# A change to a kernel

A Trainium2 kernel in raw Bass. Each change is traced through the code before it is run; then its result is given, and at the end why.

## The inputs

The reference program's inputs, by name, type and shape:

~~~text
L0_attn_hidden_states: float32 [8, 256, 512]
L0_attn_qkv_w: float32 [12288, 512]
L0_attn_out_w: float32 [512, 4096]
L0_attn_gate_w: float32 [4096, 512]
L0_attn_norm_w: float32 [4096]
L0_ffn_router_w: float32 [512, 16]
L0_ffn_router_b: float32 [16]
L0_ffn_router_bias: float32 [16]
L0_ffn_ew1: float32 [16, 512, 128]
L0_ffn_eb1: float32 [16, 128]
L0_ffn_ew2: float32 [16, 512, 128]
L0_ffn_eb2: float32 [16, 128]
L0_ffn_ew3: float32 [16, 128, 512]
L0_ffn_eb3: float32 [16, 512]
L0_ffn_sw1: float32 [512, 256]
L0_ffn_sb1: float32 [256]
L0_ffn_sw2: float32 [512, 256]
L0_ffn_sb2: float32 [256]
L0_ffn_sw3: float32 [256, 512]
L0_ffn_sb3: float32 [512]
L1_attn_Wqkv: float32 [512, 384]
L1_attn_bqkv: float32 [384]
L1_attn_Wo: float32 [128, 512]
L1_attn_bo: float32 [512]
L1_ffn_A: float32 [64, 16, 512]
L1_ffn_B: float32 [64, 512, 16]
L1_ffn_Wr: float32 [64, 512]
~~~

## The kernel

This version passes the check below. Parts that the changes do not touch are left out, as marked.

~~~python
import math
from contextlib import ExitStack
import numpy as np
import concourse.bass as bass
from concourse import mybir
F32 = mybir.dt.float32
F32R = mybir.dt.float32r
I32 = mybir.dt.int32
ALU = mybir.AluOpType
ACT = mybir.ActivationFunctionType
AX_X = mybir.AxisListType.X
P = 128
B, S, D = 8, 256, 512
T = B * S
NT = T // P
KC = D // P
GT = 512
NG = T // GT
TPG = GT // P
EPS = 1e-5
H, DH = 32, 128
NP_ = H // 2
SEC = KC * P
# ... lines 24 to 28 left out
E, INTER, GROUPS = 16, 128, 4
K1, RANK = 64, 16
NR = K1 * RANK // P
NEG = -3.0e38
L_R = 3 * SEC
L_O = L_R + KC * K1
L_A = L_O + D
L_B = L_A + NR * SEC
L_USED = L_B + NR * D
SLOT_T = 256
# ... lines 39 to 50 stand in the diff
NTHR = T // SLOT_T
C_TRI, C_ONES, C_EARLY, C_THR, C_TILE = 0, P, 2 * P, 2 * P + E * E, 2 * P + E * E + NTHR
C_ALL = C_TILE + NTILES
class Chain:
    def __init__(self, eng, sem, n=0):
        self.eng, self.sem, self.n = eng, sem, n
    def link(self, ins):
        self.n += 1
        ins.then_inc(self.sem, 1)
        self.eng.wait_ge(self.sem, self.n)
# ... lines 61 to 72 left out
        ins = pe.matmul(out, wl, mh, start=False, stop=stop and i == n - 1, skip_group_check=True)
    return ins
def two_layers(nc, x, w_pairs, o_pairs, decay, norm_w, router_w, router_rows, route_consts, token_ids, zeros, shared_w,
               shared_o, shared_b, ex, b3, l1_w, b_qkv, b_o, sel, ident_in, out):
    x_tiles = x.rearrange("b (s p) d -> (b s) p d", p=P)
    out_tiles = out.rearrange("b (s p) d -> (b s) p d", p=P)
# ... lines 79 to 81 left out
    y_slots = nc.dram_tensor("y_slots", (SLOTS, D), F32, kind="Internal").ap()
    with ExitStack() as top:
        ident = top.enter_context(nc.sbuf_tensor("ident", [P, P], F32))
        acc_at = nc.sbuf_base
        acc = top.enter_context(nc.sbuf_tensor("acc", [P, NT, D], F32))
        slot_of = top.enter_context(nc.sbuf_tensor("slot_of", [P, CHOSEN, NT], I32))
        gate_of = top.enter_context(nc.sbuf_tensor("gate_of", [P, CHOSEN, NT], F32))
        expert_of = top.enter_context(nc.sbuf_tensor("expert_of", [P, NTILES], I32))
        token_at = top.enter_context(nc.sbuf_tensor("token_at", [P, SLOTS // P], I32))
        table_in = top.enter_context(nc.semaphore("token_table_in"))
# ... lines 92 to 100 stand in the diff
                      ident, acc, acc_at, slot_of, gate_of, expert_of, token_at, table_in, experts_in, layer_one_in)
class Routing:
    def __init__(self, logits, rows, consts, work, small, sem):
# ... lines 104 to 114 left out
        self.dma_side, self.v_shift, self.a_exp = sem("dma_side"), sem("v_shift"), sem("a_exp")
        self.v_side = sem("v_side")
    def exponentials(self, a):
        a.wait_ge(self.v_shift, 1)
        a.activation(self.lg, self.lg, ACT.Exp).then_inc(self.a_exp, 1)
# ... lines 120 to 256 left out
WBLK = 2 * P
WSEC = 7 * WBLK
RAW = 2 * SEC
HT = T // 2
HTILES = HT // P
UNITS = NP_
# ... lines 263 to 319 left out
        return 1 if self.front else 2 if self.first or what in ("g", "v") else 3
# ... lines 321 to 326 left out
def attention(nc, ctx, x_tiles, xn_dram, x1_dram, token_slots, w_pairs, o_pairs, decay, norm_w, router_w,
# ... lines 328 to 330 left out
    def sb(name, shape, dt=F32):
        return ctx.enter_context(nc.sbuf_tensor(name, shape, dt))
    def sem(name):
        return ctx.enter_context(nc.semaphore(name))
    xh_at = -(-nc.sbuf_base // 32) * 32
    xh = sb("xh", [P, 8, 2, GT], F32R)
    xl_at = nc.sbuf_base
    xl_b = sb("xl", [P, 4, 2, GT], F32R)
# ... lines 339 to 358 left out
    vt = sb("vt", [P, HTILES, 2 * DH])
# ... lines 360 to 389 left out
    def xl(b):
# ... lines 391 to 393 left out
    def piece(place, i):
        return slice(place * WSEC + i * GT, place * WSEC + min((i + 1) * GT, WSEC))
# ... lines 396 to 413 left out
    class Blocks:
# ... lines 415 to 425 left out
        def transpose(self, pe, n):
            i, k = self.item(n)
            if n >= len(self.banks):
                pe.wait_ge(x_v_xl, 16 * self.m + n - len(self.banks) + 1)
            if n >= 8 and k == 0:
                pe.wait_ge(x_sum, 4 * self.m + n // 2 - 3)
            for t in range(TPG):
                ins = pe.transpose(self.bank(n)[:, t * P:(t + 1) * P], self.at[i][:, t, k * P:(k + 1) * P], ident[:])
            ins.then_inc(x_pe_xt, 1)
        def high(self, a, n):
# ... lines 436 to 438 left out
        def low(self, v, n):
# ... lines 440 to 442 left out
        def sums(self, eng):
            at, done, n = self.at, x_sum, 4 * self.m
# ... lines 445 to 452 left out
        def route(self, pe, t, bank):
            pe.wait_ge(x_v_xl, 16 * self.m + 16)
            parts = [(rwh[:, k, :], rwl[:, k, :], xh[:, (k // 2) * 2 + t, k % 2, :], xl((k // 2) * 2 + t)[:, k % 2, :])
# ... lines 456 to 510 left out
    with ExitStack() as inner:
        ps = [inner.enter_context(nc.psum_tensor(f"bank{i}", [P, GT], F32)) for i in range(8)]
# ... lines 513 to 526 left out
        gates = logits[:].rearrange("p (t e) -> p t e", e=E + 1)
        dma_w, dma_o, dma_d = [sem(f"dma_w{i}") for i in range(4)], sem("dma_o"), sem("dma_d")
        dma_x = [sem(f"dma_again{i}") for i in range(2)]
        pe_p, pe_s, pe_av, pe_out, pe_sums = (sem(n) for n in ("pe_p", "pe_s", "pe_av", "pe_out", "pe_sums"))
        a_c, a_sq, a_yh, a_root2, w_hi = (sem(n) for n in ("a_c", "a_sq", "a_yh", "a_root2", "w_hi"))
        a_s, v_s = sem("a_s"), sem("v_s")
        v_c, v_mask, v_y, v_yl, v_acc, v_sh, v_var2, v_fin, v_chain, v_nw = (
# ... lines 534 to 539 left out
        def bring(sp, r, what, src):
            place = r.place(what)
            to = w_in[:, place * WSEC:place * WSEC + RAW]
            if what == "g":
                to = to.rearrange("q (t c) -> q t c", t=2)
            sp.dma_start(to, src).then_inc(dma_w[place], 16)
        def bring_values(sp, r, k):
            place = r.place(f"v{k}")
            for t in range(2):
                at = place * WSEC + t * 2 * WBLK
                to = w_in[:, at:at + 2 * WBLK].rearrange("q (f c) -> q f c", f=2)
# ... lines 551 to 645 left out
        def half(h):
# ... lines 647 to 705 left out
            def sync(sp):
                lead, rest = experts["sync"](sp) if last else (None, None)
                def run(r):
# ... lines 709 to 800 left out
            def tensor(pe):
                lead, second, rest = experts["tensor"](pe) if last else (None, None, None)
# ... lines 803 to 1115 left out
            def scalar(a):
# ... lines 1117 to 1217 left out
                def run(r):
# ... lines 1219 to 1427 left out
            def vector(v):
                (lead_rows, lead_weights), rest = experts["vector"](v) if last else ((None, None), None)
                def mask_pieces(u, g):
# ... lines 1431 to 1435 left out
                    at = (g % 2) * 2 * P
# ... lines 1437 to 1444 left out
                def low_kq(u, g):
                    hd, b = GROUP_OF[g]
                    raw, low = ([x[:, hd, b * S:(b + 2) * S].rearrange("p (i c) -> p i c", i=2) for x in both]
# ... lines 1448 to 1453 left out
                def low_v(u, g, odd):
                    hd, b = GROUP_OF[g]
                    raw, low = (vt_odd[b // 2][:], v_odd_lo[b // 2][:]) if odd else (
                        x[:, 2 * b:2 * b + 4, :] for x in (vt, v_lo))
                    raw, low = (x.rearrange("p (i k) c -> p i k c", k=2)[:, :, 0, hd * DH:(hd + 1) * DH]
# ... lines 1459 to 1501 left out
                def gates_low(g):
                    v.wait_ge(a_gt, g + 1)
                    low = gate_t[32:64, g * GT:(g + 1) * GT]
# ... lines 1505 to 1521 left out
                def run(r):
# ... lines 1523 to 1724 left out
            def gpsimd(pool):
# ... lines 1726 to 1729 left out
                def low(r, what, half=h):
# ... lines 1731 to 1739 left out
                def low_o(r, what="o"):
                    high, out, src = (soh, sol, so_in) if what == "so" else (oh, ol, o_in)
# ... lines 1742 to 1750 left out
                def run(r):
# ... lines 1752 to 1854 left out
                if last:
                    lead, second_rows, rest = experts["gpsimd"](pool)
# ... lines 1857 to 1868 left out
        parts = [begun] + [half(h) for h in range(2)]
        with nc.Block() as block:
            @block.sync
            def _(sp):
# ... lines 1873 to 1875 left out
            def _(pe):
# ... lines 1877 to 1879 left out
            def _(a):
# ... lines 1881 to 1883 left out
            def _(v):
# ... lines 1885 to 1887 left out
            def _(pool):
                for part in parts:
                    part["gpsimd"](pool)
def routed_experts(nc, new_sem, at, ps, ex, l1_w, xn_dram, y_slots, ident, expert_of, token_at, table_in, w1h, w1l,
                   w1_late, blocks_end, blocks_used):
    end = at
    def sb(name, shape, dt=F32):
        nonlocal end
        t = nc.alloc_sbuf_tensor_at(name, shape, dt, offset=end)
        end += 4 * -(-math.prod(shape[1:]) // 8) * 8
        return t
    def pair(name, shape, dt=F32):
        return [sb(f"{name}{i}", shape, dt) for i in range(2)]
    def sem(name):
        return new_sem("e_" + name)
    W12 = 2 * SEC + 2
    raw12, raw3 = pair("eraw12", [P, W12]), pair("eraw3", [P, SEC])
    xin, cur = pair("exin", [P, 2, D]), pair("ecur", [P, 2], I32)
    bias = pair("ebias", [P, 2])
    eh = pair("eh", [P, 3 * SEC], F32R)
    el, xth, xtl = ([sb(f"{n}0", [P, c], F32R)] for n, c in (("el", 3 * SEC), ("exth", KC * SLOT_T), ("extl", KC * SLOT_T)))
    assert end <= blocks_end
    for some, n, c in ((el, "el", 3 * SEC), (xth, "exth", KC * SLOT_T), (xtl, "extl", KC * SLOT_T)):
        some.append(sb(f"{n}1", [P, c], F32R))
    xth, xtl = ([x[:].rearrange("p (k s) -> p k s", k=KC) for x in some] for some in (xth, xtl))
    l1raw = pair("l1_raw", [P, PIECE])
    s1, hf = pair("es", [P, SLOT_T]), pair("ehf", [P, SLOT_T])
    hh, hl = pair("ehh", [P, SLOT_T], F32R), pair("ehl", [P, SLOT_T], F32R)
    yb = pair("ey", [P, 2, D])
    banks = [b[:].rearrange("p (k s) -> p k s", k=2) for b in ps[0:6]]
    xt, hp, op = [banks[0:2], banks[2:4]], banks[4:6], ps[6:8]
    dma_w, dma_w3, dma_x, dma_y, dma_l1 = ([sem(f"{n}{i}") for i in range(2)]
                                           for n in ("dma_w", "dma_w3", "dma_x", "dma_y", "dma_l1"))
    a_l1, lo_l1 = sem("a_l1"), sem("lo_l1")
    pe_xt, pe_h, pe_o, a_hi, a_hi3, a_xh, a_s, a_hh, a_y, v_lo, v_xl, v_hf, v_hl, v_y, p_lo3, p_cur, p_clear = (
        sem(n) for n in ("pe_xt", "pe_h", "pe_o", "a_hi", "a_hi3", "a_xh", "a_s", "a_hh", "a_y", "v_lo", "v_xl",
                         "v_hf", "v_hl", "v_y", "p_lo3", "p_cur", "p_clear"))
# ... lines 1925 to 1938 stand in the diff
        r, b = r + (b + ahead) // 2, (b + ahead) % 2
        i = r * 2 + b
        return not isinstance(i, int) or 0 <= i < n, i, r, b
# ... lines 1942 to 1947 stand in the diff
        def load12(i, b):
            e = expert(i)
            wait(sp, v_lo, i * 2 - 2)
            sp.dma_start(raw12[b][:], ex[e, :, 0:W12]).then_inc(dma_w[b], 16)
        def load3(i, b):
# ... lines 1953 to 1968 stand in the diff
            is_tile, i, _, n = tile(r, b, 3)
            if is_tile:
# ... lines 1971 to 1979 stand in the diff
                    sp.dma_start(y_tiles[i][:, k:k + 1, :], yb[n][:, k:k + 1, :]).then_inc(dma_y[n], 16)
            elif is_tile:
                sp.wait_ge(a_y, i + 1)
                sp.wait_ge(v_y, i + 1)
# ... lines 1984 to 1994 stand in the diff
            is_tile, i, half, n = tile(r, b, 2)
            if not is_tile:
                return
            pe.wait_ge(dma_x[n], half * 32 + 32)
            for h in range(2):
                wait(pe, v_xl, i * 2 - 3 + h)
# ... lines 2001 to 2005 left out
        def inner(r, b):
            is_tile, i, _, n = tile(r, b, 1)
            if not is_tile:
                return
            pe.wait_ge(v_xl, i * 2 + 2)
            wait(pe, v_hf, i - 1)
            for j in range(2):
                pe.wait_ge(v_lo, i * 2 + j + 1)
                parts = []
# ... lines 2015 to 2018 left out
            ins.then_inc(pe_h, 1)
        def outputs(r, b):
            is_tile, i, _, n = tile(r, b, 0)
            if not is_tile:
                return
            pe.wait_ge(p_lo3, i + 1)
            pe.wait_ge(v_hl, i + 1)
            for s in range(2):
                wait(pe, (a_y, v_y)[s], i)
# ... lines 2028 to 2041 stand in the diff
                for h in range(2):
                    a.wait_ge(pe_xt, i * 2 + h + 1)
                    a.copy(xth[n][:, 2 * h:2 * h + 2, :], xt[n][h][:]).then_inc(a_xh, 1)
            is_3, i3, half3, n3 = tile(r, b, 1)
            if is_3:
                wait(a, pe_o, i3 * 2 - 2)
                a.wait_ge(dma_w3[n3], half3 * 16 + 16)
                a.copy(eh[n3][:, w(2)], raw3[n3][:]).then_inc(a_hi3, 1)
            if is_tile:
                a.wait_ge(dma_w[n], half * 16 + 16)
                wait(a, v_hf, i - 1)
                a.copy(bias[n][:], raw12[n][:, 2 * SEC:W12])
                for j in range(2):
# ... lines 2055 to 2062 stand in the diff
                a.activation(s1[n3][:], hp[n3][:, 0, :], ACT.Silu, bias=bias[n3][:, 0:1]).then_inc(a_s, 1)
                a.wait_ge(v_hf, i3 + 1)
                a.copy(hh[n3][:], hf[n3][:]).then_inc(a_hh, 1)
            is_tile, i, half, n = tile(r, b, 0)
            if is_tile:
# ... lines 2068 to 2074 stand in the diff
                v.wait_ge(a_xh, i * 2 + h + 1)
                v.tensor_tensor(xtl[n][:, 2 * h:2 * h + 2, :], xt[n][h][:], xth[n][:, 2 * h:2 * h + 2, :].bitcast(F32),
                                ALU.subtract).then_inc(v_xl, 1)
        def weights_low(i, n):
            for j in range(2):
# ... lines 2080 to 2086 stand in the diff
                weights_low(i, n)
            is_tile, i, half, n = tile(r, b, 1)
            if is_tile:
                v.wait_ge(a_s, i + 1)
                wait(v, v_hl, i - 1)
                v.scalar_tensor_tensor(hf[n][:], hp[n][:, 1, :], bias[n][:, 1:2], s1[n][:], ALU.add,
                                       ALU.mult).then_inc(v_hf, 1)
                v.wait_ge(a_hh, i + 1)
                v.tensor_tensor(hl[n][:], hf[n][:], hh[n][:].bitcast(F32), ALU.subtract).then_inc(v_hl, 1)
            is_tile, i, half, n = tile(r, b, 0)
            if is_tile:
                v.wait_ge(pe_o, i * 2 + 2)
                wait(v, dma_y[n], half * 16)
                v.tensor_copy(yb[n][:, 1, :], op[1][:]).then_inc(v_y, 1)
        return (lambda: rows_low(0, 0), lambda: weights_low(0, 0)), lambda: all_steps(v, run)
    def gpsimd(pool):
        def indices(i, n):
            pool.wait_ge(table_in, 1)
            pool.tensor_copy(cur[n][:], token_at[:, bass.ds(i * 2, 2)]).then_inc(p_cur, 1)
            pool.wait_ge(p_cur, i + 1)
        def gather(n):
            for s in range(2):
                pool.indirect_dma_start(xin[n][:, s, :], None, xn_dram,
                                        bass.IndirectOffsetOnAxis(ap=cur[n][:, s:s + 1], axis=0),
                                        bounds_check=T - 1, oob_is_err=False).then_inc(dma_x[n], 16)
        def lead():
            blocks_used(pool)
            for b in range(2):
                pool.memset(xin[b][:], 0.0).then_inc(p_clear, 1)
            pool.wait_ge(p_clear, 2)
# ... lines 2117 to 2133 stand in the diff
            if is_3:
# ... lines 2135 to 2144 stand in the diff
        nonlocal end
        t = nc.alloc_sbuf_tensor_at(name, shape, dt, offset=end)
        end += 4 * -(-math.prod(shape[1:]) // 8) * 8
# ... lines 2148 to 2159 stand in the diff
    xl = [sb(f"x1l{i}", [P, KC, GT], F32R) for i in range(2)]
    stat = sb("l1_stat", [P, TPG, 6])
# ... lines 2162 to 2165 left out
    qkv = sb("l1_qkv", [P, 3, GT])
    vt = sb("l1_v", [P, TPG, DH])
    mx = sb("l1_mx", [P, TPG])
    sm = sb("l1_sum", [P, TPG])
    oh = sb("l1_oh", [P, GT], F32R)
    ol = sb("l1_ol", [P, GT], F32R)
    sr = sb("l1_sr", [P, TPG, K1])
    left = [sb(f"l1_left{i}", [P, TPG, K1]) for i in range(2)]
# ... lines 2174 to 2184 stand in the diff
    unused = sb("l1_unused", [P, 1])
# ... lines 2186 to 2202 stand in the diff
            return pt[t - 2][:] if t >= 2 else pr[:, 2 * t:2 * t + 2, :].rearrange("p a s -> p (a s)")
        return stage[:, t, :]
    events = []
    for g in range(NG + 1):
        mix = [[("hid", g - 1, j), ("mix", g - 1, j)] if g else [] for j in range(NR)]
        if g:
            mix[1] = mix[1][1:]
# ... lines 2210 to 2228 left out
        else:
            events += sum(mix, [])
    quiet = ("combine", "rows", "stats", "norm", "top")
    QKV = (2, 0, 1)
    h_fill, h_taken, m_fill, m_taken = {}, [], {}, []
    for what, g, i in events:
        if what in ("qkv", "part", "hid"):
# ... lines 2236 to 2247 stand in the diff
        return x[0][:, i % 2 * 2:i % 2 * 2 + 2, i // 2 * S:(i // 2 + 1) * S], bank[:].rearrange("p (k s) -> p k s", k=2)
    def tensor(pe):
        def fill(banks, fills, taken, key):
            n = fills[key]
            if n >= 2:
                pe.wait_ge(*taken[n - 2])
            return banks[n % 2]
        def outputs(g, i):
            pe.wait_ge(q["v_hl"], NR * g + i + 1)
            if g == i == 0:
                pe.wait_ge(lo_late, PIECES + LATE)
            c = slice(i * D, (i + 1) * D)
            for t in range(TPG):
                m = slice(t * P, (t + 1) * P)
                ins = three_passes(pe, ob[t][:], [(hh[i % 2][:, m], hl[i % 2][:, m], wb[0][:, c], wb[1][:, c])],
                                   False, i == NR - 1)
                if i == NR - 1:
                    ins.then_inc(q["pe_out"], 1)
        def attended(g, first, last):
            pe.wait_ge(q["v_ol"], g + 1)
            for t in range(first, last):
                if g:
                    pe.wait_ge(q["v_fin"], TPG * (g - 1) + t + 1)
                tt = slice(t * P, (t + 1) * P)
                three_passes(pe, ob[t][:], [(oh[:, tt], ol[:, tt], wo[0], wo[1])], True, False)
        for what, g, i in events:
            if what in quiet:
                continue
            if what == "part":
                bank = fill(hb, h_fill, h_taken, (what, g, i))
                s0 = i // 3 * S
                for half in range(2):
                    if i % 3 == 0:
                        pe.wait_ge(q["v_xl"], 2 * (i // 3) + half + 1)
                    parts = []
                    for k in (2 * half, 2 * half + 1):
                        c = slice(i % 3 * SEC + k * P, i % 3 * SEC + (k + 1) * P)
                        parts.append((wq[0][:, c], wq[1][:, c], xh[0][:, k, s0:s0 + S], xl[0][:, k, s0:s0 + S]))
                    ins = three_passes(pe, bank[:, 0:S], parts, half == 0, half == 1)
                ins.then_inc(q["pe_h"], 1)
                continue
            if what == "hid":
# ... lines 2290 to 2297 stand in the diff
                if i == QKV[0]:
                    pe.wait_ge(q["v_xl"], KC * (g + 1))
                bank = fill(hb, h_fill, h_taken, (what, g, i))
                parts = []
                for k in range(KC):
                    c = slice(i * SEC + k * P, i * SEC + (k + 1) * P)
# ... lines 2304 to 2311 stand in the diff
                ins = three_passes(pe, bank[0:K1, :], parts, True, True)
            elif what == "route":
                pe.wait_ge(q["a_st"], g + 1)
                for t in range(TPG):
                    ins = pe.transpose(bank[:, t * K1:(t + 1) * K1], st[:, t * P:(t + 1) * P], ident[0:K1, 0:K1])
            elif what == "xt":
# ... lines 2318 to 2324 left out
            elif what == "vt":
                pe.wait_ge(q["a_qkv"], 3 * g + 4 if g else 6)
                for t in range(TPG):
                    ins = pe.transpose(bank[:, t * P:(t + 1) * P], qkv[:, 2, t * P:(t + 1) * P], ident[:])
            elif what == "score":
                if g == i == 0:
                    pe.wait_ge(q["a_qkv"], 2)
                elif i == 0:
                    pe.wait_ge(q["a_qkv"], 3 * g + 6)
                for t in range(2):
                    ins = pe.matmul(bank[:, t * S:(t + 1) * S], qkv[:, 0, i * S + t * P:i * S + (t + 1) * P],
                                    qkv[:, 1, i * S:(i + 1) * S], start=True, stop=True)
# ... lines 2337 to 2343 stand in the diff
                for kt in range(2):
                    for t in range(2):
                        ins = pe.transpose(bank[:, kt * S + t * P:kt * S + (t + 1) * P],
                                           pr[:, 2 * i + t, kt * P:(kt + 1) * P], ident[:])
            elif what == "attend":
                pe.wait_ge(q["a_pt"], 2 * g + 2)
                for b in range(2):
# ... lines 2351 to 2373 stand in the diff
            if what == ("norm" if g else "stats"):
                n = g + 2 if g else i + 1
                t2 = slice(0, TPG) if g else slice(2 * i, 2 * i + 2)
                a.wait_ge(q["v_var"], n)
                a.activation(root[:, t2], var[:, t2], ACT.Sqrt).then_inc(q["a_root"], 1)
                if n == 2:
                    a.activation(unused[:], ident[:, 0:1], ACT.Exp)
            if (what, i) == ("top", 0):
                a.wait_ge(q["v_nm"], g + 1)
                for t in range(TPG):
                    ins = a.activation(gates[:, t, :], sr[:, t, :], ACT.Exp, bias=nm[:, t:t + 1])
                ins.then_inc(q["a_rexp"], 1)
            if what in quiet or what in ("route", "hid"):
                continue
            if what == "part":
# ... lines 2389 to 2391 left out
                a.wait_ge(q["pe_h"], n + 1)
                a.activation(qkv[:, i % 3, i // 3 * S:(i // 3 + 1) * S], hb[n % 2][:, 0:S], ACT.Identity,
                             bias=bq[:, i % 3:i % 3 + 1]).then_inc(q["a_qkv"], 1)
                continue
            if what == "qkv":
                n = h_fill[what, g, i]
                a.wait_ge(q["pe_h"], n + 1)
                if g:
# ... lines 2400 to 2405 stand in the diff
                a.wait_ge(q["v_max"], 2 * g + i + 1)
                for t in range(2):
# ... lines 2408 to 2410 left out
                ins.then_inc(q["a_exp"], 1)
                continue
            a.wait_ge(q["pe_m"], n + 1)
            if what == "xt":
                a.copy(*x_part(xh, g, i, bank)).then_inc(q["a_xh"], 1)
            elif what == "scores_t":
                a.copy(st, bank[0:K1, :]).then_inc(q["a_st"], 1)
# ... lines 2418 to 2439 stand in the diff
                    v.wait_ge(dma_y[choice][i], 16)
                    if choice:
                        v.wait_ge(q["v_comb"], 2 * i + 1)
                    v.scalar_tensor_tensor(acc[:, i, :], rows_of(0, choice, i), gate_of[:, choice, i:i + 1],
                                           acc[:, i, :], ALU.mult, ALU.add).then_inc(q["v_comb"], 1)
# ... lines 2445 to 2468 left out
            if what == "combine":
                for t in range(TPG):
# ... lines 2471 to 2474 left out
                    v.scalar_tensor_tensor(acc[:, tt, :], rows_of(g, i, t), gate_of[:, i, tt:tt + 1],
                                           acc[:, tt, :], ALU.mult, ALU.add).then_inc(q["v_comb"], 1)
# ... lines 2477 to 2496 left out
            if what == "top" and i == 0:
# ... lines 2498 to 2500 left out
                v.tensor_scalar(nm[:], top8[:, 0, :, 0], -1.0, None, ALU.mult).then_inc(q["v_nm"], 1)
# ... lines 2502 to 2505 left out
            if what == "top" and i == 1:
# ... lines 2507 to 2513 left out
                continue
            if what == "top":
                v.wait_ge(q["a_rexp"], g + 1)
# ... lines 2517 to 2526 stand in the diff
            if what == "route":
                v.wait_ge(q["pe_m"], n + 1)
                v.tensor_copy(sr[:].rearrange("p t k -> p (t k)"), bank[:, 0:TPG * K1]).then_inc(q["v_r"], 1)
                v.wait_ge(q["v_r"], g + 1)
            elif what == "score":
                v.wait_ge(q["pe_m"], n + 1)
                t2 = slice(2 * i, 2 * i + 2)
                c.link(v.tensor_reduce(mx[:, t2], bank[:].rearrange("p (t s) -> p t s", t=2), AX_X, ALU.max))
                v.tensor_scalar(mx[:, t2], mx[:, t2], -SCALE, None, ALU.mult).then_inc(q["v_max"], 1)
                v.wait_ge(q["a_exp"], 2 * g + i + 1)
# ... lines 2537 to 2540 left out
                ins.then_inc(q["v_prob"], 1)
            elif what == "xt":
# ... lines 2543 to 2571 stand in the diff
                pool.wait_ge(q["pe_m"], m_fill["attend", g - 1, 0] + 1)
            elif g:
                pool.wait_ge(q["pe_m"], m_fill["xt", g - 1, KC - 1] + 1)
            for t in tiles:
                tt = g * TPG + t
                pool.indirect_dma_start(
                    rows_of(g, i, t), None, y_slots,
                    bass.IndirectOffsetOnAxis(ap=slot_of[:, i, tt:tt + 1], axis=0)).then_inc(dma_y[i][t], 16)
        for done, n in stored:
            pool.wait_ge(done, n)
# ... lines 2582 to 2590 stand in the diff
                    pool.wait_ge(q["v_xn"], g + 2)
                pool.tensor_tensor(acc[:, t, :], acc[:, t, :], bo[:], ALU.add).then_inc(q["p_bo"], 1)
            if g + 1 < NG:
                gather(g + 1, 0)
                gather(g + 1, 1)
# ... lines 2596 to 2606 stand in the diff
        sp.wait_ge(q["dma_out"], 16 * NT)
    return {"sync": sync, "tensor": tensor, "scalar": scalar, "vector": vector, "gpsimd": gpsimd}
# ... lines 2609 to 2623 left out
def layouts(a):
    qkv = a["L0_attn_qkv_w"].reshape(H, 3, DH, KC, P).transpose(0, 1, 4, 3, 2)
# ... lines 2626 to 2634 left out
    wa = a["L1_ffn_A"].reshape(NR, P, KC, P).transpose(3, 0, 2, 1).reshape(P, NR * SEC)
    wb = a["L1_ffn_B"].transpose(0, 2, 1).reshape(NR, P, D).transpose(1, 0, 2).reshape(P, NR * D)
# ... lines 2637 to 2671 left out
~~~

## The check

Each version is built for the chip and then run in the instruction-level simulator with its race detector on. The run must end, and the outputs must be finite and agree with the reference within bounds. A version can fail by a data race, a semaphore race, a deadlock, NaN or inf, wrong values, a read of memory that it has not written, or a refusal by the build. The simulator fills memory that was never written with NaN and refuses most reads of bytes that still belong to an earlier tile.

## Change 1, to the kernel above

~~~diff
--- before.py
+++ after.py
@@ -39,12 +39,12 @@
 CHOSEN = 2
 NTILES = E + (CHOSEN * T - E) // SLOT_T
 SLOTS = NTILES * SLOT_T
-PIECES = NTILES - 3
-PIECE = 8 * -(-L_B // (8 * PIECES))
-L_CUT = PIECES * PIECE
+PIECE_A, PIECE = 2 * P, 192
+PIECES_A = NR * SEC // PIECE_A
+PIECES = PIECES_A + L_A // PIECE
 L_ALL = L_USED
 LATE = 4
-LATE_COLS = (L_USED - L_CUT) // LATE
+LATE_COLS = NR * D // LATE
 STEP = next(n for n in range(9, NTILES) if math.gcd(n, NTILES) == 1)
 BACK = pow(STEP, -1, NTILES)
 ROUND = 1.5 * 2.0 ** 23
@@ -92,9 +92,9 @@
         w1_at = nc.sbuf_top - 2 * 4 * L_ALL
         w1h, w1l = (nc.alloc_sbuf_tensor_at(f"l1_w{c}", [P, L_ALL], F32R, offset=w1_at + 4 * L_ALL * i)
                     for i, c in enumerate("hl"))
-        w1_late = nc.alloc_sbuf_tensor_at("l1_w_late", [P, L_USED - L_CUT], F32, offset=w1_at + 4 * (L_ALL + L_CUT))
+        w1_late = nc.alloc_sbuf_tensor_at("l1_w_late", [P, L_USED - L_B], F32, offset=w1_at + 4 * (L_ALL + L_B))
         experts_in = (ex, l1_w, xn_dram, y_slots, ident, expert_of, token_at, table_in, w1h, w1l, w1_late)
-        layer_one_in = (w1h, w1l, w1_late, b_qkv, b_o, sel, ident, acc, slot_of, gate_of, y_slots, out_tiles)
+        layer_one_in = (w1h, w1l, w1_late, b_qkv, b_o, ident, acc, slot_of, gate_of, y_slots, out_tiles)
         with ExitStack() as ctx:
             attention(nc, ctx, x_tiles, xn_dram, x1_dram, token_slots, w_pairs, o_pairs, decay, norm_w, router_w,
                       router_rows, route_consts, token_ids, zeros, shared_w, shared_o, shared_b, b3, ident_in,
@@ -1910,7 +1910,7 @@
     for some, n, c in ((el, "el", 3 * SEC), (xth, "exth", KC * SLOT_T), (xtl, "extl", KC * SLOT_T)):
         some.append(sb(f"{n}1", [P, c], F32R))
     xth, xtl = ([x[:].rearrange("p (k s) -> p k s", k=KC) for x in some] for some in (xth, xtl))
-    l1raw = pair("l1_raw", [P, PIECE])
+    l1raw = pair("l1_raw", [P, PIECE_A])
     s1, hf = pair("es", [P, SLOT_T]), pair("ehf", [P, SLOT_T])
     hh, hl = pair("ehh", [P, SLOT_T], F32R), pair("ehl", [P, SLOT_T], F32R)
     yb = pair("ey", [P, 2, D])
@@ -1925,14 +1925,21 @@
     y_tiles = y_slots.rearrange("(p i s) d -> i p s d", p=P, s=2)
     def w(j):
         return slice(j * SEC, (j + 1) * SEC)
-    def all_steps(eng, run):
+    def all_steps(eng, run, cut=None):
+        last = NTILES // 2 - 2
         run(-1, 1)
         for b in range(2):
             run(0, b)
-        with eng.Fori(1, NTILES // 2 - 2) as r:
+        with eng.Fori(1, cut or last) as r:
             for b in range(2):
-                run(r, b)
-        for r in range(NTILES // 2 - 2, (NTILES + 1) // 2):
+                run(r, b, True)
+        if cut:
+            for b in range(2):
+                run(cut, b)
+            with eng.Fori(cut + 1, last) as r:
+                for b in range(2):
+                    run(r, b, False)
+        for r in range(last, (NTILES + 1) // 2):
             for b in range(2):
                 run(r, b)
     def tile(r, b, ahead, n=NTILES):
@@ -1942,6 +1949,19 @@
     def wait(eng, sem_, n):
         if not isinstance(n, int) or n > 0:
             eng.wait_ge(sem_, n)
+    by_gate = l1_w[:, L_B:L_USED].rearrange("(b r) (a d) -> r a b d", r=RANK, d=D)
+    def of_a(i, a_first):
+        return i < PIECES_A if isinstance(i, int) else a_first
+    def piece(i, a_first):
+        if of_a(i, a_first):
+            return bass.ds(L_A + i * PIECE_A, PIECE_A)
+        return bass.ds((i - PIECES_A) * PIECE, PIECE)
+    def split_parts(i, a, b, a_first):
+        if of_a(i, a_first):
+            to = [w[:, L_A:L_B].rearrange("p (k f) -> p k f", k=KC)[:, 2 * b:2 * b + 2, bass.ds(a * P, P)] for w in (w1h, w1l)]
+            return to, l1raw[b][:, 0:PIECE_A].rearrange("p (k f) -> p k f", k=2)
+        c = piece(i, a_first)
+        return [w[:, c] for w in (w1h, w1l)], l1raw[b][:, 0:PIECE]
     def sync(sp):
         def expert(i):
             return sp.value_load(expert_of[0:1, bass.ds(i, 1)], min_val=0, max_val=E - 1)
@@ -1953,16 +1973,17 @@
             e = expert(i)
             wait(sp, p_lo3, i - 1)
             sp.dma_start(raw3[b][:], ex[e, :, W12:W12 + SEC]).then_inc(dma_w3[b], 16)
-        def load_piece(i, b):
+        def load_piece(i, b, a_first):
             if isinstance(i, int) and i == 0:
                 sp.wait_ge(pe_xt, 4)
             wait(sp, lo_l1, i - 1)
-            sp.dma_start(l1raw[b][:], l1_w[:, bass.ds(i * PIECE, PIECE)]).then_inc(dma_l1[b], 16)
+            n = PIECE_A if of_a(i, a_first) else PIECE
+            sp.dma_start(l1raw[b][:, 0:n], l1_w[:, piece(i, a_first)]).then_inc(dma_l1[b], 16)
         def lead():
             blocks_used(sp)
             load12(0, 0)
             load3(0, 0)
-        def run(r, b):
+        def run(r, b, a_first=True):
             is_tile, i, _, n = tile(r, b, 4)
             if is_tile:
                 load12(i, n)
@@ -1971,9 +1992,10 @@
                 load3(i, n)
             is_tile, i, _, n = tile(r, b, 0)
             if isinstance(i, int) and i == NTILES - LATE:
-                for k in range(LATE):
-                    c = slice(k * LATE_COLS, (k + 1) * LATE_COLS)
-                    sp.dma_start(w1_late[:, c], l1_w[:, L_CUT + c.start:L_CUT + c.stop]).then_inc(dma_l1[0], 16)
+                for k in range(NR):
+                    for j in range(2):
+                        to = w1_late[j:P:2, k * D:(k + 1) * D]
+                        sp.dma_start(to, by_gate[NR * j + k]).then_inc(dma_l1[0], 16)
             if is_tile and isinstance(i, int) and i == NTILES - 1:
                 for k, done in enumerate((a_y, v_y)):
                     sp.wait_ge(done, i + 1)
@@ -1984,11 +2006,11 @@
                 sp.dma_start(y_tiles[i], yb[n][:]).then_inc(dma_y[n], 16)
             is_piece, i, _, n = tile(r, b, 2, PIECES)
             if is_piece:
-                load_piece(i, n)
+                load_piece(i, n, a_first)
         def rest():
             load12(1, 1)
             run(-1, 0)
-            all_steps(sp, run)
+            all_steps(sp, run, PIECES_A // 2 - 1)
         return lead, rest
     def tensor(pe):
         def rows_transposed(r, b):
@@ -2028,14 +2050,14 @@
                 m = slice(s * P, (s + 1) * P)
                 three_passes(pe, op[s][:], [(hh[n][:, m], hl[n][:, m], eh[n][:, w(2)], el[n][:, w(2)])], True,
                              True).then_inc(pe_o, 1)
-        def run(r, b):
+        def run(r, b, a_first=True):
             if not isinstance(r, int) or r >= 0:
                 rows_transposed(r, b)
             inner(r, b)
             outputs(r, b)
         return lambda: rows_transposed(-1, 0), lambda: rows_transposed(-1, 1), lambda: all_steps(pe, run)
     def scalar(a):
-        def run(r, b):
+        def run(r, b, a_first=True):
             is_tile, i, half, n = tile(r, b, 2)
             if is_tile:
                 wait(a, pe_h, i - 1)
@@ -2055,8 +2077,9 @@
                     a.copy(eh[n][:, w(j)], raw12[n][:, w(j)]).then_inc(a_hi, 1)
             is_piece, k, half_k, nk = tile(r, b, 0, PIECES)
             if is_piece:
+                (high, _), raw = split_parts(k, half_k, nk, a_first)
                 a.wait_ge(dma_l1[nk], half_k * 16 + 16)
-                a.copy(w1h[:, bass.ds(k * PIECE, PIECE)], l1raw[nk][:]).then_inc(a_l1, 1)
+                a.copy(high, raw).then_inc(a_l1, 1)
             if is_3:
                 a.wait_ge(pe_h, i3 + 1)
                 wait(a, v_hf, i3 - 1)
@@ -2068,7 +2091,7 @@
                 a.wait_ge(pe_o, i * 2 + 1)
                 wait(a, dma_y[n], half * 16)
                 a.copy(yb[n][:, 0, :], op[0][:]).then_inc(a_y, 1)
-        return lambda: run(-1, 0), lambda: all_steps(a, run)
+        return lambda: run(-1, 0), lambda: all_steps(a, run, PIECES_A // 2)
     def vector(v):
         def rows_low(i, n):
             for h in range(2):
@@ -2080,7 +2103,7 @@
                 v.wait_ge(a_hi, i * 2 + j + 1)
                 v.tensor_tensor(el[n][:, w(j)], raw12[n][:, w(j)], eh[n][:, w(j)].bitcast(F32),
                                 ALU.subtract).then_inc(v_lo, 1)
-        def run(r, b):
+        def run(r, b, a_first=True):
             is_tile, i, half, n = tile(r, b, 2)
             if is_tile:
                 rows_low(i, n)
@@ -2117,17 +2140,17 @@
             for b in range(2):
                 indices(b, b)
                 gather(b)
-        def run(r, b):
+        def run(r, b, a_first=True):
             is_tile, i, half, n = tile(r, b, 4)
             if is_tile:
                 wait(pool, dma_x[n], half * 32)
                 indices(i, n)
                 pool.wait_ge(pe_xt, i * 2 - 2)
-            is_piece, k, _, nk = tile(r, b, -1, PIECES)
+            is_piece, k, half_k, nk = tile(r, b, -1, PIECES)
             if is_piece:
-                c = bass.ds(k * PIECE, PIECE)
+                (high, low), raw = split_parts(k, half_k, nk, a_first)
                 pool.wait_ge(a_l1, k + 1)
-                pool.tensor_tensor(w1l[:, c], l1raw[nk][:], w1h[:, c].bitcast(F32), ALU.subtract).then_inc(lo_l1, 1)
+                pool.tensor_tensor(low, raw, high.bitcast(F32), ALU.subtract).then_inc(lo_l1, 1)
             if is_tile:
                 gather(n)
             is_3, i3, _, n3 = tile(r, b, 1)
@@ -2135,10 +2158,10 @@
                 pool.wait_ge(a_hi3, i3 + 1)
                 pool.tensor_tensor(el[n3][:, w(2)], raw3[n3][:], eh[n3][:, w(2)].bitcast(F32),
                                    ALU.subtract).then_inc(p_lo3, 1)
-        return lead, lambda: run(-1, 0), lambda: all_steps(pool, run)
+        return lead, lambda: run(-1, 0), lambda: all_steps(pool, run, PIECES_A // 2)
     return {"sync": sync, "tensor": tensor, "scalar": scalar, "vector": vector, "gpsimd": gpsimd,
             "stored": [(dma_y[b], 16 * ((NTILES + 1 - b) // 2 + (b == (NTILES - 1) % 2))) for b in range(2)], "late": (dma_l1[0], a_l1, lo_l1)}
-def layer_one(nc, new_sem, at, ps, w1h, w1l, w1_late, b_qkv, b_o, sel_in, ident, acc, slot_of, gate_of, y_slots, out_tiles,
+def layer_one(nc, new_sem, at, ps, w1h, w1l, w1_late, b_qkv, b_o, ident, acc, slot_of, gate_of, y_slots, out_tiles,
               stored, late):
     end = at
     def sb(name, shape, dt=F32):
@@ -2148,12 +2171,11 @@
         return t
     def sem(name):
         return new_sem(name)
-    wq, wr, wo, wa, wb = ((w1h[:, a:b], w1l[:, a:b])
-                          for a, b in ((0, L_R), (L_R, L_O), (L_O, L_A), (L_A, L_B), (L_B, L_USED)))
+    wq, wr, wo, wb = ((w1h[:, a:b], w1l[:, a:b])
+                          for a, b in ((0, L_R), (L_R, L_O), (L_O, L_A), (L_B, L_USED)))
     stage = sb("l1_stage", [P, TPG, D])
     pr = sb("l1_p", [P, TPG, S])
     pt = [sb(f"l1_pt{i}", [P, 2 * S]) for i in range(2)]
-    sel = sb("l1_sel", [2 * K1, NR * P], F32R)
     bq = sb("l1_bq", [P, 3])
     bo = sb("l1_bo", [P, D])
     xh = [sb(f"x1h{i}", [P, KC, GT], F32R) for i in range(2)]
@@ -2174,11 +2196,10 @@
     top8 = sb("l1_top8", [P, 2, TPG, 8])
     nm = sb("l1_nm", [P, TPG])
     rz = sb("l1_rz", [P, TPG])
-    gg = sb("l1_g", [P, TPG, 2, K1])
-    gates = gg[:, :, 0, :]
-    ghl = sb("l1_ghl", [2 * K1, GT], F32R)
+    gates = sb("l1_gates", [P, TPG, K1])[:]
+    gg = sb("l1_g", [P, TPG, K1, 2])
+    gt = sb("l1_gt", [2 * K1, GT])
     st = sb("l1_scores_t", [K1, GT])[:]
-    gs = sb("l1_gs", [P, GT])
     hf = sb("l1_hf", [P, GT])
     hh = [sb(f"l1_hh{i}", [P, GT], F32R) for i in range(2)]
     hl = [sb(f"l1_hl{i}", [P, GT], F32R) for i in range(2)]
@@ -2186,17 +2207,16 @@
     assert end <= nc.sbuf_top - 2 * 4 * L_ALL
     mb, hb, ob = ps[0:2], ps[2:4], ps[4:8]
     dma_c = sem("l1_dma_c")
-    s_sel = sem("l1_sel_ready")
     SCALE = float(np.float32(1.0) / np.sqrt(np.float32(DH)))
-    names = ("pe_h", "pe_m", "pe_out", "a_qkv", "a_vt", "a_st", "a_exp", "a_rexp", "a_gh", "a_pt", "a_oh", "a_ge", "a_hh",
-             "v_chain", "v_r", "v_nm", "v_max", "v_prob", "v_g", "v_gl", "v_ol", "v_hf", "v_hl", "v_fin",
+    names = ("pe_h", "pe_m", "pe_out", "a_qkv", "a_vt", "a_st", "a_exp", "a_rexp", "a_gh", "a_pt", "a_oh", "a_hh",
+             "v_chain", "v_r", "v_nm", "v_max", "v_prob", "v_g", "v_ol", "v_hf", "v_hl", "v_fin",
              "v_var", "a_root", "v_xn", "a_xh", "v_xl", "p_bo", "v_comb", "dma_out")
     q = {n: sem(f"l1_{n}") for n in names}
     dma_y = [[sem(f"l1_dma_y{i}_{t}") for t in range(TPG)] for i in range(CHOSEN)]
-    dma_sel = sem("l1_dma_sel")
-    sel_raw = [gs, hf]
+    dma_bo = sem("l1_dma_bo")
+    by_rank = [w[:, L_A:L_B].rearrange("p (k m r) -> p r k m", k=KC, r=NR) for w in (w1h, w1l)]
     dma_late, a_late, lo_late = late
-    late_cols = [(slice(L_CUT + k * LATE_COLS, L_CUT + (k + 1) * LATE_COLS), slice(k * LATE_COLS, (k + 1) * LATE_COLS))
+    late_cols = [(slice(L_B + k * LATE_COLS, L_B + (k + 1) * LATE_COLS), slice(k * LATE_COLS, (k + 1) * LATE_COLS))
                  for k in range(LATE)]
     def rows_of(g, i, t):
         if i:
@@ -2236,12 +2256,12 @@
             h_fill[what, g, i] = len(h_taken)
             h_taken.append({"part": (q["a_qkv"], i + 1), "qkv": (q["a_qkv"], 3 * g + (i + 1) % 3 + 4),
                             "hid": (q["v_hf"], NR * g + i + 1)}[what])
-        if what not in ("qkv", "part", "hid") and what not in quiet:
+        if what not in ("qkv", "part", "hid", "mix") and what not in quiet:
             m_fill[what, g, i] = len(m_taken)
             m_taken.append({"route": (q["v_r"], g + 1), "vt": (q["a_vt"], g + 1),
-                            "score": (q["a_exp"], 2 * g + i + 1), "scores_t": (q["a_st"], g + 1), "gates": (q["v_gl"], g + 1),
+                            "score": (q["a_exp"], 2 * g + i + 1), "scores_t": (q["a_st"], g + 1), "gates": (q["a_gh"], g + 1),
                             "probs": (q["a_pt"], 2 * g + i + 1), "attend": (q["v_ol"], g + 1),
-                            "mix": (q["a_ge"], NR * g + i + 1), "xt": (q["v_xl"], KC * g + i + 1)}[what])
+                            "xt": (q["v_xl"], KC * g + i + 1)}[what])
     def x_part(x, g, i, bank):
         if g:
             return x[g % 2][:, i, :], bank[:]
@@ -2290,8 +2310,8 @@
                 bank = fill(hb, h_fill, h_taken, (what, g, i))
                 parts = []
                 for k in range(KC):
-                    c = slice(i * SEC + k * P, i * SEC + (k + 1) * P)
-                    parts.append((wa[0][:, c], wa[1][:, c], xh[g % 2][:, k, :], xl[g % 2][:, k, :]))
+                    wah, wal = (w[:, i, k, :] for w in by_rank)
+                    parts.append((wah, wal, xh[g % 2][:, k, :], xl[g % 2][:, k, :]))
                 three_passes(pe, bank[:], parts, True, True).then_inc(q["pe_h"], 1)
                 continue
             if what == "qkv":
@@ -2304,8 +2324,15 @@
                     parts.append((wq[0][:, c], wq[1][:, c], xh[g % 2][:, k, :], xl[g % 2][:, k, :]))
                 three_passes(pe, bank[:], parts, True, True).then_inc(q["pe_h"], 1)
                 continue
-            if what != "mix":
-                bank = fill(mb, m_fill, m_taken, (what, g, i))
+            if what == "mix":
+                if i == 0:
+                    attended(g, 0, TPG)
+                else:
+                    outputs(g, i - 1)
+                if i == NR - 1:
+                    outputs(g, i)
+                continue
+            bank = fill(mb, m_fill, m_taken, (what, g, i))
             if what == "scores_t":
                 parts = [(wr[0][:, k * K1:(k + 1) * K1], wr[1][:, k * K1:(k + 1) * K1], xh[g % 2][:, k, :],
                           xl[g % 2][:, k, :]) for k in range(KC)]
@@ -2337,7 +2364,7 @@
             elif what == "gates":
                 pe.wait_ge(q["v_g"], g + 1)
                 for t in range(TPG):
-                    ins = pe.transpose(bank[:, t * P:(t + 1) * P], gg[:, t, :, :].rearrange("p c k -> p (c k)"),
+                    ins = pe.transpose(bank[:, t * P:(t + 1) * P], gg[:, t, :, :].rearrange("p k c -> p (k c)"),
                                        ident[:])
             elif what == "probs":
                 pe.wait_ge(q["v_prob"], 2 * g + i + 1)
@@ -2351,23 +2378,9 @@
                     for kt in range(2):
                         ins = pe.matmul(bank[:, b * S:(b + 1) * S], vt[:, 2 * b + kt, :],
                                         pt[b][:, kt * S:(kt + 1) * S], start=kt == 0, stop=kt == 1)
-            elif what == "mix":
-                if g == i == 0:
-                    attended(g, 0, 2)
-                bank = fill(mb, m_fill, m_taken, (what, g, i))
-                if i == 0:
-                    pe.wait_ge(q["v_gl"], g + 1)
-                    pe.wait_ge(s_sel, 2)
-                ins = pe.matmul(bank[:], sel[:, i * P:(i + 1) * P], ghl[:], start=True, stop=True)
             ins.then_inc(q["pe_m"], 1)
-            if what == "mix" and i == 0:
-                attended(g, 0 if g else 2, TPG)
-            if what == "mix" and i:
-                outputs(g, i - 1)
-            if what == "mix" and i == NR - 1:
-                outputs(g, i)
     def scalar(a):
-        a.wait_ge(dma_late, 16 * (-(-PIECES // 2) + LATE))
+        a.wait_ge(dma_late, 16 * (-(-PIECES // 2) + 2 * NR))
         for c, src in late_cols:
             a.copy(w1h[:, c], w1_late[:, src]).then_inc(a_late, 1)
         for what, g, i in events:
@@ -2400,6 +2413,10 @@
                     a.wait_ge(q["pe_m"], m_fill["attend", g - 1, 0] + 1)
                 a.activation(qkv[:, i, :], hb[n % 2][:], ACT.Identity, bias=bq[:, i:i + 1]).then_inc(q["a_qkv"], 1)
                 continue
+            if what == "mix":
+                a.wait_ge(q["v_hf"], NR * g + i + 1)
+                a.copy(hh[i % 2][:], hf[:]).then_inc(q["a_hh"], 1)
+                continue
             n = m_fill[what, g, i]
             bank = mb[n % 2]
             if what == "score":
@@ -2418,22 +2435,20 @@
             elif what == "vt":
                 a.copy(vt[:].rearrange("p t d -> p (t d)"), bank[:]).then_inc(q["a_vt"], 1)
             elif what == "gates":
-                a.copy(ghl[:], bank[:]).then_inc(q["a_gh"], 1)
+                if g:
+                    a.wait_ge(q["v_hf"], NR * g)
+                a.copy(gt[:], bank[:]).then_inc(q["a_gh"], 1)
             elif what == "probs":
                 a.copy(pt[i][:], bank[:]).then_inc(q["a_pt"], 1)
             elif what == "attend":
                 a.copy(oh[:], bank[:]).then_inc(q["a_oh"], 1)
-            elif what == "mix":
-                a.copy(gs[:], bank[:]).then_inc(q["a_ge"], 1)
-                a.wait_ge(q["v_hf"], NR * g + i + 1)
-                a.copy(hh[i % 2][:], hf[:]).then_inc(q["a_hh"], 1)
     def vector(v):
         for k, (cols, src) in enumerate(late_cols):
             v.wait_ge(a_late, PIECES + k + 1)
             v.tensor_tensor(w1l[:, cols], w1_late[:, src], w1h[:, cols].bitcast(F32), ALU.subtract).then_inc(lo_late, 1)
         c = Chain(v, q["v_chain"])
         for what, g, i in events:
-            if what in ("vt", "qkv", "part", "hid", "probs", "scores_t"):
+            if what in ("vt", "qkv", "part", "hid", "probs", "scores_t", "gates"):
                 continue
             if what == "rows":
                 for choice in range(CHOSEN):
@@ -2517,10 +2532,29 @@
                 c.link(v.tensor_tensor(gates, gates, left[0][:], ALU.mult))
                 c.link(v.tensor_reduce(rz[:], gates, AX_X, ALU.add))
                 c.link(v.reciprocal(rz[:], rz[:]))
+                if g:
+                    v.wait_ge(q["pe_m"], m_fill["gates", g - 1, 0] + 1)
                 for t in range(TPG):
-                    ins = v.tensor_scalar(gates[:, t, :], gates[:, t, :], rz[:, t:t + 1], 2.0, ALU.mult, ALU.mult)
-                c.link(ins)
-                v.tensor_copy(gg[:, :, 1, :], gates).then_inc(q["v_g"], 1)
+                    ins = v.tensor_scalar(gg[:, t, :, :], gates[:, t, :, None].to_broadcast([P, K1, 2]), rz[:, t:t + 1], 2.0, ALU.mult, ALU.mult)
+                ins.then_inc(q["v_g"], 1)
+                continue
+            if what == "mix":
+                h = h_fill["hid", g, i]
+                v.wait_ge(q["pe_h"], h + 1)
+                if i == 0:
+                    v.wait_ge(q["a_gh"], g + 1)
+                if NR * g + i:
+                    v.wait_ge(q["v_hl"], NR * g + i)
+                v.tensor_tensor(hf[:], hb[h % 2][:], gt[:], ALU.mult).then_inc(q["v_hf"], 1)
+                v.wait_ge(q["a_hh"], NR * g + i + 1)
+                v.tensor_tensor(hl[i % 2][:], hf[:], hh[i % 2][:].bitcast(F32),
+                                ALU.subtract).then_inc(q["v_hl"], 1)
+                if i == NR - 1:
+                    for t in range(TPG):
+                        tile = acc[:, g * TPG + t, :]
+                        v.wait_ge(q["pe_out"], g * TPG + t + 1)
+                        v.wait_ge(q["p_bo"], g * TPG + t + 1)
+                        v.tensor_tensor(tile, ob[t][:], tile, ALU.add).then_inc(q["v_fin"], 1)
                 continue
             n = m_fill[what, g, i]
             bank = mb[n % 2]
@@ -2543,29 +2577,9 @@
                 v.wait_ge(q["a_xh"], KC * g + i + 1)
                 high, left_in = x_part(xh, g, i, bank)
                 v.tensor_tensor(x_part(xl, g, i, bank)[0], left_in, high.bitcast(F32), ALU.subtract).then_inc(q["v_xl"], 1)
-            elif what == "gates":
-                v.wait_ge(q["a_gh"], g + 1)
-                low = ghl[K1:2 * K1, :]
-                v.tensor_tensor(low, bank[K1:2 * K1, :], low.bitcast(F32), ALU.subtract).then_inc(q["v_gl"], 1)
             elif what == "attend":
                 v.wait_ge(q["a_oh"], g + 1)
                 v.tensor_tensor(ol[:], bank[:], oh[:].bitcast(F32), ALU.subtract).then_inc(q["v_ol"], 1)
-            elif what == "mix":
-                h = h_fill["hid", g, i]
-                v.wait_ge(q["pe_h"], h + 1)
-                v.wait_ge(q["a_ge"], NR * g + i + 1)
-                if NR * g + i:
-                    v.wait_ge(q["v_hl"], NR * g + i)
-                v.tensor_tensor(hf[:], hb[h % 2][:], gs[:], ALU.mult).then_inc(q["v_hf"], 1)
-                v.wait_ge(q["a_hh"], NR * g + i + 1)
-                v.tensor_tensor(hl[i % 2][:], hf[:], hh[i % 2][:].bitcast(F32),
-                                ALU.subtract).then_inc(q["v_hl"], 1)
-                if i == NR - 1:
-                    for t in range(TPG):
-                        tile = acc[:, g * TPG + t, :]
-                        v.wait_ge(q["pe_out"], g * TPG + t + 1)
-                        v.wait_ge(q["p_bo"], g * TPG + t + 1)
-                        v.tensor_tensor(tile, ob[t][:], tile, ALU.add).then_inc(q["v_fin"], 1)
     def gpsimd(pool):
         def gather(g, i, tiles=range(TPG)):
             if g and i:
@@ -2582,9 +2596,7 @@
         for t in range(TPG):
             for i in range(CHOSEN):
                 gather(0, i, [t])
-        pool.wait_ge(dma_sel, 80)
-        for j in range(2):
-            pool.tensor_copy(sel[:, j * D:(j + 1) * D], sel_raw[j][:]).then_inc(s_sel, 1)
+        pool.wait_ge(dma_bo, 16)
         for g in range(NG):
             for t in range(g * TPG, (g + 1) * TPG):
                 if t % TPG == 0:
@@ -2596,11 +2608,7 @@
     def sync(sp):
         sp.dma_start(bq[:], b_qkv).then_inc(dma_c, 16)
         sp.wait_ge(q["v_xn"], 2)
-        sp.dma_start(bo[:], b_o.partition_broadcast(P)).then_inc(dma_sel, 16)
-        for j in range(2):
-            for half in range(2):
-                sp.dma_start(sel_raw[j][half * K1:(half + 1) * K1, :],
-                             sel_in[:, j * D:(j + 1) * D]).then_inc(dma_sel, 16)
+        sp.dma_start(bo[:], b_o.partition_broadcast(P)).then_inc(dma_bo, 16)
         for t in range(NT):
             sp.wait_ge(q["v_fin"], t + 1)
             sp.dma_start(out_tiles[t], acc[:, t, :]).then_inc(q["dma_out"], 16)
~~~

### Trace

1. Hunks in order.
 - Constants: PIECE_A, PIECES_A, PIECES, LATE_COLS.
 - `w1_late` starts at L_B; `sel` leaves layer one's arguments.
 - `l1raw` has 256 columns; `all_steps` gains `cut`.
 - `by_gate`, `of_a`, `piece` and `split_parts` are new; sync, scalar and pool use them. Late loads become 16 DMAs on `dma_l1[0]`.
 - Layer one drops `sel`, `gs`, `ghl`, `s_sel`, `a_ge`, `v_gl`; `gates`, `gt` and `dma_bo` are new and `gg` has a new shape.
 - `mix` leaves the `mb` banks; PE `hid` reads `by_rank`; scalar, vector, pool and sync follow.

2. Constants. NTILES = 16 + 4080//256 = 31, NR = 8, L_A = 2304, L_B = 6400, L_USED = 10496. PIECES_A = 4096/256 = 16 and PIECES = 16 + 2304/192 = 28, the old count. Non-A pieces end at 12*192 = 2304 = L_A, with no hole. LATE_COLS is 1024, so four of them end at 10496. `w1_late` covers exactly the B columns of w1l.

3. Do the loops pick the right branch of `of_a`? `last` is 13.
 - Sync, cut 7, ahead 2: r = 1..6 gives pieces 4..15, all A. r = 7 gives 16, 17 as integers, so the integer test decides. r = 8..12 gives 18..27 with False.
 - Scalar, cut 8, ahead 0: r = 1..7 gives 2..15; r = 8 gives 16, 17; r = 9..12 gives 18..25; the tail gives 26, 27.
 - Pool, cut 8, ahead -1: r = 1..7 gives 1..14; r = 8 gives 15 and 16, both integers; then 17 onward.
 PE and vector pass no cut, and their `run` accepts the third argument. All branches match.

4. Layout of A. DRAM piece 2a+b holds section a, k = 2b and 2b+1, m = 0..127. It is stored at k*1024 + a*128 + m, so the in-k offset is hidden index h. `by_rank[:, i, k, m]` reads k*1024 + 8m + i, hence h = 8m + i. The gate of h is h//16 = m//2. `gg` is `(k c)` with c = 2, so the transpose puts gate k on partitions 2k and 2k+1. These agree. The stationary read has column step 8, within an ordinary access pattern.

5. Layout of B. `wb` puts row h on partition h%128, block h//128. `by_gate[8j+k]` is [a, b, d] with h = 128a + 16b + 8j + k, so the gate is 8a+b. Section k needs row 8m+k on partition m = 2*gate + j. Target `w1_late[j:P:2, ...]` takes gates in order at m = 2*gate+j. Correct. Is the operand legal? The destination is [64, 512] and the source [8, 8, 512], with equal element counts. The Trainium skill takes an SBUF side's partitions from dim 0; the destination written here has a single partition dim, step two. Whether the builder wants equal shapes is not shown; this stays a risk.

6. Late counts. `dma_l1[0]` receives 14 even pieces plus 16 DMAs = 30, so 480, matching `-(-PIECES // 2) + 2 * NR`. Could a late increment satisfy scalar's wait for piece 26 (224)? Late issues come at step 27, after the sync store of tile 26, whose visible form waits on `a_y`. Scalar handles piece 26 before its `a_y` for tile 26. The steady store lines are partly omitted, but their placement has not moved. This closes.

7. Low parts reordered: pieces 26 and 27 now hold columns 1920..2304, the output weights. `attended(0, 0, TPG)` reads them before `pe.wait_ge(q["v_hl"]...)` and the `lo_late` wait in `outputs`. Is anything ordering pool's write? Pool does piece 27 at step 28, and in that step afterwards issues the `p_lo3` instruction for tile 29. PE waits for `p_lo3` of tiles 29 and 30. The skill describes each Q7 as taking instruction N+1 only after its share of N, and completion needs all eight, so the later completion implies the earlier. Query weights (pieces 16 to 23) are covered too. w1h is covered by `a_late` on the vector path.

8. `gates`. Vector writes `gg` after `pe_m` for the previous gates transpose; `gates` itself is read only by vector after `a_rexp`. Scalar copies to `gt` after `pe_m`, and `if g: a.wait_ge(q["v_hf"], NR * g)` protects the earlier readers. Could that wait deadlock if gates(g) precedes mix(g-1, 7)? The event list is partly omitted. The old code overwrote single `ghl` at gates(g), and mix(g-1, 7) still read it, so the correct version requires mix first. Scalar has then already done copy 7. Closed.

9. The removed `pe_m`/`a_ge` of mix guarded `hh` and `hl`. Copy i overwrites the slot read by outputs(i-2), issued in PE's mix i-1. Scalar waits `v_hf` i+1, and vector waited for `pe_h` of hid i. For i = 2..7, hid i follows mix i-1 on PE, and matmuls complete in program order. For i = 0 and 1 the previous group's outputs 6 and 7 were issued in mix(g-1, 7), in an earlier iteration. `hf` is held by `a_hh` and `v_hl`. Ordered.

10. Bank accounting. `mix` is absent from `m_fill`, takes no `mb` bank and gives no `pe_m`. Scalar and vector branch before `m_fill[...]`. `gates` is released by `a_gh` alone, and vector no longer reads it. `attended` still waits `v_ol` and `v_fin`; `outputs(g, 7)` waits v_hl = 8g+8, supplied by vector mix 7. No cycle appears.

11. Operands: the `hf` product has one PSUM input and one SBUF input. The `gg` write is [P, 64, 2] from a zero-step broadcast. Removing `sel` shifts `bq` and `bo`. If both layouts share a base, `bq` falls on xin0, last used by tile 30, whose `a_y`/`v_y` sync has awaited. `bo` comes after `v_xn`, and pool waits `dma_bo` 16. Space: `l1raw` adds 192 bytes and layer one shrinks.

12. Weighing. No certain fault was found. The riskiest new access is PE's early read of w1l output weights, closed by `p_lo3` in pool order. The remaining doubt is build acceptance of the [64, 512] against [8, 8, 512] DMA. The forecast is a pass.

Verdict before the run: it passes the check (chance of passing: 70 in 100).

### Result

The version passed the check. It also gave the right result on a Trainium2 chip.

## Why change 1 passed

A near version deadlocked:

~~~text
DeadlockException: Deadlock detected!
simulate(): machine quiescent with 45 timeline(s) still parked — deadlock:
  core 0 I-11233: parked on SemWait { wait: SyncWait { sync_type: semaphore, id: 187, ant_name: Some("e_dma_w31"), wait_mode: sem_ge_imm, wait_value: Some(240), wait_reg: None }, receive_overhead_ns: 8 }
  core 0 I-14056: parked on SemWait { wait: SyncWait { sync_type: semaphore, id: 199, ant_name: Some("e_a_hi"), wait_mode: sem_ge_imm, wait_value: Some(61), wait_reg: None }, receive_overhead_ns: 7 }
[cut]
~~~

From that version to this one:

~~~diff
--- before.py
+++ after.py
@@ -40,5 +40,5 @@
 NTILES = E + (CHOSEN * T - E) // SLOT_T
 SLOTS = NTILES * SLOT_T
-PIECE_A, PIECE = 2 * P, 288
+PIECE_A, PIECE = 2 * P, 192
 PIECES_A = NR * SEC // PIECE_A
 PIECES = PIECES_A + L_A // PIECE
@@ -1911,5 +1911,5 @@
         some.append(sb(f"{n}1", [P, c], F32R))
     xth, xtl = ([x[:].rearrange("p (k s) -> p k s", k=KC) for x in some] for some in (xth, xtl))
-    l1raw = pair("l1_raw", [P, PIECE])
+    l1raw = pair("l1_raw", [P, PIECE_A])
     s1, hf = pair("es", [P, SLOT_T]), pair("ehf", [P, SLOT_T])
     hh, hl = pair("ehh", [P, SLOT_T], F32R), pair("ehl", [P, SLOT_T], F32R)
@@ -1962,5 +1962,5 @@
             return to, l1raw[b][:, 0:PIECE_A].rearrange("p (k f) -> p k f", k=2)
         c = piece(i, a_first)
-        return [w[:, c] for w in (w1h, w1l)], l1raw[b][:]
+        return [w[:, c] for w in (w1h, w1l)], l1raw[b][:, 0:PIECE]
     def sync(sp):
         def expert(i):
~~~

The riskiest place is the piece count against the loop ranges. `return not isinstance(i, int) or 0 <= i < n` tests no bound when `i` is a loop value, so inside `Fori` every stage runs pieces whatever `PIECES` is. Sync, two ahead, reaches piece 12*2+1+2 = 27 with `last` 13. The line `PIECE_A, PIECE = 2 * P, 192` makes `PIECES` 16 + 12 = 28, so the last loop piece is a real one and the integer tails of scalar and pool finish it.

With 288 the count is 16 + 8 = 24. Sync still loads up to piece 27. Scalar's loop ends at 25 and pool's at 24; their tails skip everything from 24 up, so `lo_l1` stops at 25. Sync's `wait(sp, lo_l1, i - 1)` for piece 27 needs 26 and never passes. Sync is then parked in run(12, 1), before `load3` of tile 29 and `load12` of tile 30.

The message fits: `e_dma_w31` at 240 is scalar's 14*16+16 for tile 29, and `e_a_hi` at 61 is vector's 30*2+1 for tile 30. Sync's own wait is not in the printed part of the message; its place follows from the code. The deciding rule comes from the code.

The trace in hindsight. The forecast was right. Step 2 fixed the count at 28 and step 3 ran the loops to sync's piece 27 and the tails to 26 and 27, which is the needed agreement. Step 3 asked only about the A branch, though; it never stated that `tile` drops its bound inside `Fori`, so the real risk was closed by numbers and not named. One side remark is false: step 6 calls the steady store lines partly omitted, but the listing and the diff together print them all, with the waits on `a_y` and `v_y` ahead of the store, so its conclusion holds without that reserve. Step 8 rested on the partly omitted event list and on an inference from the old code; step 9 also leans on that list. The pass settles step 5's doubt: the build accepts the [64, 512] destination with the [8, 8, 512] source, and the chip result agrees.

To carry over. When a piece size changes in a pipeline whose bound test is skipped for loop values, compare the new piece count with the highest piece each engine's hardware loop reaches, and with what the integer tails then skip.
